# A change to a kernel

A Trainium2 kernel in raw Bass for eight cores. Each change is traced through the code before it is run; then its result is given, and at the end why.

## The inputs

From the reference program:

~~~python
kernel_name = 'mk_prb_d2_jaxref_r8_d1d3a8'
~~~

The reference program's inputs, by name, type and shape, before any split over the cores:

~~~text
L0_attn_x: float32 [4, 1024, 128]
L0_attn_WQ: float32 [128, 128]
L0_attn_WK: float32 [128, 128]
L0_attn_WO: float32 [128, 128]
L0_attn_Winv: float32 [128, 128]
L0_attn_U_b: float32 [128, 64]
L0_attn_V_b: float32 [128, 64]
L0_attn_W_b: float32 [128, 64]
L0_attn_bias_b: float32 [128]
L0_attn_U_t: float32 [128, 64]
L0_attn_V_t: float32 [128, 64]
L0_attn_W_t: float32 [128, 64]
L0_attn_X_t: float32 [128, 64]
L0_attn_bias_t: float32 [128]
L0_attn_alpha_bi: float32 []
L0_attn_alpha_tri: float32 []
L0_ffn_W1: float32 [8, 128, 512]
L0_ffn_b1: float32 [8, 512]
L0_ffn_W2: float32 [8, 256, 128]
L0_ffn_b2: float32 [8, 128]
L0_ffn_Wr: float32 [128, 8]
L0_ffn_br: float32 [8]
L1_attn_c_attn_w: float32 [128, 384]
L1_attn_c_attn_b: float32 [384]
L1_attn_c_proj_w: float32 [128, 128]
L1_attn_c_proj_b: float32 [128]
L1_ffn_w_freq_real: float32 [128, 128]
L1_ffn_w_freq_imag: float32 [128, 128]
L1_ffn_bias: float32 [128]
~~~

## The kernel

This version passes the check below. Parts that the changes do not touch are left out, as marked.

~~~python
from contextlib import ExitStack
import numpy as np
import concourse.bass as bass
from concourse import mybir
F32 = mybir.dt.float32
F32R = mybir.dt.float32r
ALU = mybir.AluOpType
ACT = mybir.ActivationFunctionType
AX = mybir.AxisListType
B, T, D, R = 4, 1024, 128, 64
E, HF = 8, 256
NH, HD = 16, 8
ST = 4
MASK = -10000.0
FAR = -1.0e38
EPS = 1e-5
N_CORES = 8
HALVES = N_CORES // B
P = 128
OWN = T // HALVES
NO = OWN // P
NG = OWN // ST
NTL = NO + 1
TOK = NTL * P
NX = NO + ST
CHUNKS = ((0, 3), (3, 5))
R_AT = (4, 2)
WARM = (23, 2)
LN2_AT = 5
QK_AT = E - 1
X2B = (6, 3)
SCALE = float(np.float32(1) / np.sqrt(np.float32(HD)))
LN1 = (slice(0, 3), slice(3, NX))
KW = 2 * NG + P
HG = 4
GH = NH // HG
KQ = 3 * HD
KM = KQ + 2
KC = TOK + NG
KO = 26
KB = 28
PARTS = ("own", "other", "local")
EARLY = dict(ident=P, Wr=E, br=E, desc=E, flag=1, nflag=1, otherm=1, low=2)
# ... lines 44 to 46 left out
def columns(pack):
    at, out = 0, {}
    for name, n in pack.items():
        out[name] = slice(at, at + n)
        at += n
    return out, at
class Chain:
    def __init__(self, eng, sem):
        self.eng, self.sem, self.n = eng, sem, 0
    def __call__(self, ins):
        self.n += 1
        ins.then_inc(self.sem, 1)
        self.eng.wait_ge(self.sem, self.n)
PAIRS = NO // 2
UNITS = HG * PAIRS
PW = 2 * P
MID = CHUNKS[0][1] * P
PIECES = [[("Q", 0, MID), ("K", 0, MID), ("K", MID, TOK), ("Q", MID, OWN)],
          [("Q", 0, MID), ("K", 0, MID), ("K", MID, TOK), ("Q", MID, OWN)],
         [("Q", 0, MID), ("K", 0, MID), ("K", MID, TOK), ("Q", MID, OWN)],
         [("K", 0, OWN), ("K", OWN, TOK), ("Q", 0, OWN)]]
MISC = "VYKMU"
MB = 6
LEAD_MB = (6, 7, 6, 7, 4, 5, 6, 7, 4, 5, 4, 7, 5, 6, 4)
AB = (0, 1, 2)
SB = (3, 4, 5)
FB = (0, 1)
OB = 7
V_SLOTS = (((2, 5),), ((5, 6), (0, 2)))
EARLY_STEPS = [("K", 0, 0), ("K", 0, 1)]
GAP_STEPS = [("V", 0, 0), ("K", 1, 0), ("K", 1, 1), ("K", 2, 0)]
def late_steps():
    steps = [("K", 0, 2), ("V", 0, 1), ("A", 0, 0), ("A", 0, 1), ("K", 0, 3), ("A", 0, 2), ("K", 1, 2), ("A", 0, 3),
             ("K", 1, 3), ("N", 0, 0), ("A", 1, 0), ("K", 2, 1), ("Y", 0, 0), ("M", 0, 0), ("A", 1, 1), ("K", 2, 3)]
    ends = [("K", 2, 2), ("K", 3, 0), ("K", 3, 1), ("K", 3, 2), ("Y", 0, 1)]
    for u in range(UNITS):
        more = u + 1 < UNITS
        steps += [("G", u, 0)]
        steps += [("A", u + 1, 2)] * more
        steps += [("G", u, 1)]
        steps += [("A", u + 1, 3)] * more
        if u:
            steps += [("P", u - 1, i) for i in range(len(PARTS))] + [("O", u - 1, 0)]
        steps += [("N", u + 1, 0)] * more
        if u + 2 < UNITS:
            steps += [("A", u + 2, 0)]
        steps += [("B", u, 0), ("L", u, 0)]
        steps += [("M", u + 1, 0)] * more
        steps += [("T", u - 1, 0)] * (u > 0)
        steps += [("B", u, 1), ("L", u, 1)]
        if u + 2 < UNITS:
            steps += [("A", u + 2, 1)]
        steps += ends[u:u + 1]
    u = UNITS - 1
    return steps + [("U", 0, 0), ("P", u, 0), ("P", u, 1), ("F", 0, 0), ("P", u, 2), ("O", u, 0), ("T", u, 0), ("U", 1, 0),
                    ("F", 1, 0)]
STEPS = late_steps()
ALL_STEPS = EARLY_STEPS + GAP_STEPS + STEPS
PIECE = {step[1:]: n for n, step in enumerate(s for s in ALL_STEPS if s[0] == "K")}
DVE_PIECE = PIECE[0, 2]
def fill_banks():
    steps = sum(kind in MISC for kind, _, _ in ALL_STEPS)
    order = LEAD_MB + (MB,) * (steps - len(LEAD_MB))
    return [(b, order[:n].count(b)) for n, b in enumerate(order)]
def score_fills():
    return {step: 2 * k for k, step in enumerate(s for s in STEPS if s[0] in "GL")}
FILLS = fill_banks()
SCORES = score_fills()
FILL_OF = {step: n for n, step in enumerate(s for s in ALL_STEPS if s[0] in MISC)}
FILLS_OF = {b: sum(f[0] == b for f in FILLS) for b in (4, 5, 6, 7)}
SLOTS = 4
class Walk:
    def run(self, do, steps):
        for step in steps:
            self.step = step
            do(self, *step)
    def fills(self):
        return FILL_OF[self.step]
    def misc(self):
        return FILLS[self.fills()][0]
    def of_bank(self):
        return FILLS[self.fills()][1]
    def piece(self):
        return PIECE[self.step[1:]]
def build(nc, a, out):
    with ExitStack() as ctx:
        def sb(name, shape, dt=F32):
            return ctx.enter_context(nc.sbuf_tensor(name, shape, dt))
        def sem(name):
            return ctx.enter_context(nc.semaphore(name))
        banks = ctx.enter_context(nc.psum_tensor("banks", [P, 8, 512], F32))
        bank = [banks[:, i, :] for i in range(8)]
# ... lines 139 to 158 left out
        KE = 6
# ... lines 160 to 167 left out
        CW = max(hi - lo for lo, hi in CHUNKS) * P
# ... lines 169 to 172 left out
        identr = sb("identr", [P, P], F32R)
        xn2, xn2T = sb("xn2", [P, NTL, D]), sb("xn2T", [P, TOK])
        xn2h, xn2l = sb("xn2h", [P, TOK], F32R), sb("xn2l", [P, TOK], F32R)
        wreph, wrepl = sb("wreph", [P, 2, NH, 32], F32R), sb("wrepl", [P, 2, NH, 32], F32R)
        wrep = w1["wrep"].rearrange("p (k h e) -> p k h e", k=2, h=NH)
        bqs, bl, lowq = sb("bqs", [P, HG]), sb("bl", [P, 2, HG]), sb("lowq", [P, 1])
        aT, G = sb("aT", [P, 2, D]), sb("G", [P, D])
# ... lines 180 to 216 left out
        bb_ready, g_ps, g_sb = sem("bb_ready"), sem("g_ps"), sem("g_sb")
# ... lines 218 to 223 left out
        xn2_ready, xn2_ps, xn2T_ready, xn2l_ready = sem("xn2_ready"), sem("xn2_ps"), sem("xn2T_ready"), sem("xn2l_ready")
        wreph_ready, wrepl_ready, identr_ready = sem("wreph_ready"), sem("wrepl_ready"), sem("identr_ready")
# ... lines 226 to 236 left out
        def sub(c, t):
            return slice((t - CHUNKS[c][0]) * P, (t - CHUNKS[c][0] + 1) * P)
        def strided(lo, hi):
            return slice(TOK + lo // ST, TOK + min(hi, OWN) // ST)
        def every(lo, hi):
            return slice(ST - 1, min(hi, OWN) - lo, ST)
        def converted(piece):
            if piece == DVE_PIECE:
                return k0_ready, 1
            return qk_ready, piece + (piece < DVE_PIECE)
        def last_keys(g):
            return max(PIECE[g, m] for m, v in enumerate(PIECES[g]) if v[0] == "K")
        def values_of(tile, h):
            lo = (tile * NH + h) * (HD + 1)
            return vall[:, lo:lo + 32]
        def pair(p):
            return slice(p * PW, (p + 1) * PW)
        def misc_full(eng, wk):
            eng.wait_ge(m_ps, wk.fills() + 1)
        @block.sync
        def _(sp):
            sp.dma_start(x[:, LN1[0], :], a["x"][:, LN1[0], :]).then_inc(x_in, 16)
            sp.dma_start(x[:, LN1[1], :], a["x"][:, LN1[1], :]).then_inc(xo_in, 16)
            for e in range(E):
                sp.dma_start(experts[:, e, :], a["experts"][e]).then_inc(expert_in[e], 16)
                if e == 1:
                    sp.dma_start(pack0[:, 0:B1], a["pack0"][:, 0:B1]).then_inc(pack0_in, 16)
                if e == 3:
                    sp.dma_start(rcount[:, :], a["rcount"]).then_inc(rcount_in, 16)
            sp.dma_start(pack1[:, :], a["pack1"]).then_inc(pack1_in, 16)
            for i in range(2):
                sp.wait_ge(out_ready, i + 1)
                sp.dma_start(out[:, 2 * i:2 * i + 2, :], x[:, 2 * i:2 * i + 2, :]).then_inc(out_done, 16)
            sp.wait_ge(out_done, 2 * 16)
        @block.scalar
        def _(act):
            S = nc.scalar
# ... lines 274 to 277 left out
            def xn2_out(c):
                act.wait_ge(xn2_ps, c + 1)
                S.activation(xn2h[:, cols[c]], bank[X2B[c]][:, 0:width[c]], ACT.Copy).then_inc(xn2h_ready, 1)
            def xn2T_out(c):
                act.wait_ge(xn2l_ready, c + 1)
                S.activation(xn2T[:, cols[c]], bank[X2B[c]][:, 0:width[c]], ACT.Copy).then_inc(xn2T_ready, 1)
            def high(e):
                act.wait_ge(expert_in[e], 16)
                S.activation(W1h[e], experts[:, e, 0:2 * HF], ACT.Copy).then_inc(w1h_ready, 1)
            def xT_out(c):
                act.wait_ge(xl_ready, c + 1)
                S.activation(xnT[:, cols[c]], bank[6 + c][:, 0:width[c]], ACT.Copy).then_inc(xT_ready, 1)
            def xh_out(c):
                act.wait_ge(xT_ps, c + 1)
                S.activation(xh[:, cols[c]], bank[6 + c][:, 0:width[c]], ACT.Copy).then_inc(xh_ready, 1)
            def layer1(wk, kind, g, i):
                if kind == "K":
                    misc_full(act, wk)
                    side, lo, hi = PIECES[g][i]
                    piece, n = wk.piece(), hi - lo
                    if piece >= SLOTS:
                        act.wait_ge(*converted(piece - SLOTS))
                    act.wait_ge(identr_ready, 4)
                    o = bank[wk.misc()][:, 0:n]
                    if piece == DVE_PIECE:
# ... lines 303 to 308 left out
                    S.activation(hp[piece % SLOTS][:, 0:n], o, ACT.Identity, scale=(lowq[:, :], e_["low"][:, 1:2])[k],
                                 bias=bl[:, k, g:g + 1]).then_inc(hp_ready if piece == DVE_PIECE else m_used[wk.misc()], 1)
                elif kind == "V":
                    misc_full(act, wk)
# ... lines 313 to 321 left out
                elif kind in "GL":
                    for m in range(2):
                        f, r = SCORES[wk.step] + m, 2 * i + m
                        act.wait_ge(s_ps, f + 1)
                        if g >= 2:
                            act.wait_ge(p_used, len(PARTS) * (g - 1))
                        n, at = (2 * PW, 2 * r * PW) if kind == "G" else (PW, (2 * GH + r) * PW)
                        S.activation(pT[:, g % 2, at:at + n], bank[SB[f % 3]][:, 0:n], ACT.Exp).then_inc(p_ready, 1)
                elif kind == "O":
                    act.wait_ge(p_used, len(PARTS) * (g + 1))
                    if g >= 2:
                        act.wait_ge(t_used, g - 1)
# ... lines 334 to 344 left out
            def weights_out():
                act.wait_ge(pack0_in, 16)
                S.activation(bb[:, 0:1], w["bias_b"], ACT.Identity, scale=w["al_bi"], bias=w["bias_b"]).then_inc(bb_ready, 1)
                act.wait_ge(set1_ps, 1)
                S.activation(w["vb"][:, R:2 * R], bank[4][:, 0:R], ACT.Copy)
                S.activation(w["wb"][:, R:2 * R], bank[4][:, R:2 * R], ACT.Copy)
                S.activation(woT[:, :], bank[4][:, 2 * R:2 * R + D], ACT.Copy).then_inc(set1_sb, 1)
                act.wait_ge(bb_ready, 1)
                S.activation(bb[:, 1:2], w["bias_t"], ACT.Identity, scale=w["al_tri"], bias=bb[:, 0:1]).then_inc(bb_ready, 1)
            def others():
                act.wait_ge(ln_ready, 2)
                for t in range(NTL, NX):
                    S.activation(xst[:, t, :], x[:, t, :], ACT.Identity, scale=ln[:, 5, t:t + 1],
                                 bias=ln[:, 6, t:t + 1]).then_inc(xno_ready, 1)
                act.wait_ge(early_in, 16)
                S.activation(identr[:, :], ident, ACT.Copy).then_inc(identr_ready, 1)
            def folded():
                act.wait_ge(set2_ps, 1)
                S.activation(L[:, :], bank[6][:, 0:6 * R], ACT.Copy)
                S.activation(Lh[:, 0:6 * R], bank[6][:, 0:6 * R], ACT.Copy)
                S.activation(Lh[:, 6 * R:7 * R], w["xt"], ACT.Copy)
                S.activation(UB[:, :], bank[6][:, 6 * R:6 * R + D], ACT.Identity, scale=w["al_rows"])
                S.activation(UT, bank[7][0:R, 0:D], ACT.Identity, scale=w["al_tri"][0:R, :])
                S.activation(b2a[0:1, :], bank[7][0:1, D:2 * D], ACT.Copy).then_inc(set2_sb, 1)
            def z_high(c):
                act.wait_ge(z_ready, 2 * c + 1)
                S.activation(zh[:, cols[c]], z[:, cols[c]], ACT.Copy).then_inc(zh_ready, 1)
            def half_difference():
                act.wait_ge(dif_ready, 1)
                S.activation(gs[:, 3, :], gs[:, 2, :], ACT.Tanh, scale=0.5).then_inc(tanh_ready, 1)
            def routing_out():
                act.wait_ge(small_in, 2 * 16)
                act.wait_ge(w9_ps, 1)
                S.activation(w9T[:, 0:512], bank[6][R:R + E + 1, :], ACT.Copy)
                S.activation(w9T[:, 512:TOK], bank[6][R + 32:R + 32 + E + 1, 0:P], ACT.Copy).then_inc(w9T_ready, 1)
            for c in range(2):
                n = width[c]
                for e in range(E):
# ... lines 383 to 416 left out
                    if c == 0 and e == E - 1:
                        act.wait_ge(pack1_in, 16)
                        S.activation(wreph[:, :, :, :], wrep, ACT.Copy).then_inc(wreph_ready, 1)
                        act.wait_ge(mask_ready, 1)
                        S.activation(mloc_r[:, :], mloc[:, :], ACT.Copy).then_inc(identr_ready, 1)
                        S.activation(lowq[:, :], e_["low"][:, 0:1], ACT.Copy, scale=SCALE)
                        S.activation(bl[:, 1, :], w1["bqk"][:, HG:2 * HG], ACT.Identity, scale=e_["low"][:, 1:2])
                        S.activation(bqs[:, :], w1["bqk"][:, 0:HG], ACT.Copy, scale=SCALE).then_inc(identr_ready, 1)
                        act.wait_ge(identr_ready, 3)
                        S.activation(bl[:, 0, :], bqs[:, :], ACT.Identity, scale=e_["low"][:, 0:1]).then_inc(identr_ready, 1)
                    if c == 1 and e == 1:
                        act.wait_ge(rank_ps, 1)
# ... lines 429 to 434 left out
                        S.activation(bvT[:, :], bank[7][:, 0:P], ACT.Copy).then_inc(rows_ready, 1)
                    if c == 1 and e == LN2_AT:
                        xn2_out(0)
                    if c == 1 and e == LN2_AT + 1:
                        xn2T_out(0)
                        act.wait_ge(shift_ps, 1)
                        S.activation(shift[:, :], bank[7][:, 0:D], ACT.Copy).then_inc(shift_sb, 1)
                    if c == 1 and e == QK_AT:
                        wk.run(layer1, EARLY_STEPS)
            S.activation(ln[:, 4, 0:1], ones[:, 0:1], ACT.Exp)
            wk.run(layer1, GAP_STEPS[0:2])
            act.wait_ge(g_ps, 1)
            S.activation(aT[:, :, :], bank[0][:, 0:2 * D].rearrange("p (k n) -> p k n", k=2), ACT.Copy,
                         scale=1.0 / D).then_inc(g_sb, 1)
            xn2_out(1)
            wk.run(layer1, GAP_STEPS[2:3] + STEPS[0:1])
            xn2T_out(1)
            act.wait_ge(g_ps, 2)
            S.activation(G[:, :], bank[1][:, 0:D], ACT.Copy).then_inc(g_sb, 1)
            wk.run(layer1, GAP_STEPS[3:] + STEPS[1:])
        @block.gpsimd
        def _(pool):
            G_ = nc.gpsimd
            link = Chain(pool, g_chain)
            link(G_.memset(power[:, :], -0.5))
            G_.memset(qm[:, :, :].bitcast(F32), 0.0).then_inc(warm_ready, 1)
            G_.memset(ones[:, :], 1.0)
            G_.memset(w9[:, :, 0:1], 1.0).then_inc(g_const, 1)
            def root(t, turn):
                pool.wait_ge(var_ready, turn)
                G_.tensor_tensor(ln[:, 2, t], ln[:, 1, t], power[:, t], ALU.pow).then_inc(root_ready, 1)
            def low(e):
                pool.wait_ge(w1h_ready, e + 1)
                G_.tensor_tensor(W1l[e], experts[:, e, 0:2 * HF], W1h[e].bitcast(F32),
                                 ALU.subtract).then_inc(w1l_ready, 1)
# ... lines 470 to 472 left out
            low(2)
            pool.wait_ge(xn_ready, 2)
            pool.wait_ge(xno_ready, ST - 1)
            G_.tensor_tensor(gsum[:, 0, :], xst[:, NO, :], xst[:, NO + 1, :], ALU.add)
            link(G_.tensor_tensor(gsum[:, 1, :], xst[:, NO + 2, :], xst[:, NO + 3, :], ALU.add))
            G_.tensor_tensor(gsum[:, 2, :], gsum[:, 0, :], gsum[:, 1, :], ALU.add).then_inc(gsum_ready, 1)
            low(3)
            low(4)
            pool.wait_ge(set2_sb, 1)
            G_.tensor_tensor(Ll[:, 0:6 * R], L[:, :], Lh[:, 0:6 * R].bitcast(F32), ALU.subtract)
            G_.tensor_tensor(Ll[:, 6 * R:7 * R], w["xt"], Lh[:, 6 * R:7 * R].bitcast(F32), ALU.subtract).then_inc(Ll_ready, 1)
            def z_low(c):
                pool.wait_ge(zh_ready, c + 1)
                G_.tensor_tensor(zl[:, cols[c]], z[:, cols[c]], zh[:, cols[c]].bitcast(F32), ALU.subtract).then_inc(zl_ready, 1)
            z_low(0)
# ... lines 488 to 491 left out
            def masks_transposed():
                G_.memset(rank[:, :], 0.0)
                G_.memset(pick[:, :, :], 0.0)
                link(G_.memset(mloc[:, :], 0.0))
                pool.wait_ge(early_in, 16)
                for k in range(2):
                    rows = pick[:, k, :].rearrange("p (r e) -> p r e", r=GH)
# ... lines 499 to 512 left out
            def clear():
                link(G_.memset(nm[:, :, :, :, :].bitcast(F32), 0.0))
                link(G_.memset(nm[:, :, :, :, KO].rearrange("p k t r -> p (k t) r").bitcast(F32), 1.0))
                for half in range(2):
                    for t in range(2):
                        last = G_.memset(nm[64 * half:64 * half + 64, :, t, :, KB + 2 * t + half].bitcast(F32), 1.0)
                    link(last)
                G_.memset(vall[:, (2 + NO) * NH * (HD + 1):], 0.0)
                G_.memset(vaug[:, 0:2, :, HD:HD + 1], 1.0)
                pool.wait_ge(twice_ready, 2)
                link(G_.tensor_copy(vaug[:, 2:, :, HD], twice[:, 1:2].unsqueeze(2).broadcast_to([P, NO, NH])))
                pool.sem_inc(mask_ready, 1)
            def masks_clear():
                link(G_.memset(mask1[:, :, :], 0.0))
            def masks_global():
                G_.affine_select(out=mask1[:, :, NG:2 * NG], in_=mask1[:, :, NG:2 * NG], compare_op=ALU.is_ge, fill=MASK,
                                 base=-(ST - 1), pattern=[[P, NO], [-ST, NG]], channel_multiplier=1)
                pool.wait_ge(early_in, 16)
                G_.tensor_tensor(mask1[:, :, 0:NG], ones[:, 0:NO * NG].rearrange("p (t k) -> p t k", t=NO),
                                 e_["otherm"].unsqueeze(2).broadcast_to([P, NO, NG]), ALU.mult)
            def masks_local():
                link(G_.affine_select(out=mask1[:, :, 2 * NG:KW], in_=mask1[:, :, 2 * NG:KW], compare_op=ALU.is_ge,
                                      fill=MASK, base=0, pattern=[[0, NO], [-1, P]], channel_multiplier=1))
                for lo, other in ((0, 64), (64, 0)):
                    last = G_.memset(mask1[lo:lo + 64, :, 2 * NG + other:2 * NG + other + 64], FAR)
                link(last)
                pool.sem_inc(mask_ready, 1)
            def weights_low():
                pool.wait_ge(wreph_ready, 1)
                G_.tensor_tensor(wrepl[:, :, :, :], wrep, wreph[:, :, :, :].bitcast(F32),
                                 ALU.subtract).then_inc(wrepl_ready, 1)
# ... lines 544 to 549 left out
            root(slice(*CHUNKS[0]), 3)
            def layer1(wk, kind, g, i):
                if kind == "K":
                    side, lo, hi = PIECES[g][i]
                    piece, n = wk.piece(), hi - lo
                    if piece == DVE_PIECE:
                        pool.wait_ge(k0_ready, 1)
                    else:
                        halves = kt[piece % SLOTS][:, 0:n], hp[piece % SLOTS][:, 0:n]
                        pool.wait_ge(m_used[wk.misc()], wk.of_bank() + 1)
                        if side == "K" and lo < OWN:
                            at = every(lo, hi)
                            G_.tensor_tensor(ks[g][:, strided(lo, hi)], halves[0][:, at], halves[1][:, at].bitcast(F32),
                                             ALU.subtract)
                        dst = qs[:, g, lo:hi] if side == "Q" else ks[g][:, lo:hi]
                        G_.tensor_tensor(dst, halves[0], halves[1].bitcast(F32), ALU.subtract).then_inc(qk_ready, 1)
                    if piece == last_keys(g):
                        pool.wait_ge(*converted(piece))
                        pool.wait_ge(rows_ready, 1)
                        G_.tensor_tensor(km[:, g, :, :], ks[g][:, OWN:KC].bitcast(F32).unsqueeze(1).broadcast_to([P, 2, PW]),
                                         marks[:, :, :], ALU.add).then_inc(km_ready, 1)
                elif kind == "Y" and i == 1:
                    pool.wait_ge(shift_sb, 1)
                    pool.wait_ge(m_used[wk.misc()], wk.of_bank() + 1)
                    G_.tensor_tensor(x[:, 0:NO, :], x[:, 0:NO, :], shift[:, :].unsqueeze(1).broadcast_to([P, NO, D]),
                                     ALU.add).then_inc(shifted, 1)
            wk = Walk()
            wk.run(layer1, EARLY_STEPS)
            root(slice(*CHUNKS[1]), 4)
            wk.run(layer1, GAP_STEPS + STEPS)
        @block.vector
        def _(dve):
            link = Chain(dve, d_chain)
            V = nc.vector
            def variance(t):
                for k in range(t.start, t.stop):
                    last = V.bn_aggr(moments[:, k, :], stats[:, k, :])
                link(last)
                V.tensor_scalar(ln[:, 1, t], moments[:, t, 1], EPS, None, ALU.add).then_inc(var_ready, 1)
            def inverse_sd(t, turn):
                mean = moments[:, t, 0]
                var, r, s0, rstd, nmr = (ln[:, k, t] for k in (1, 2, 3, 5, 6))
                dve.wait_ge(root_ready, turn)
                link(V.tensor_tensor(s0, r, r, ALU.mult))
                link(V.scalar_tensor_tensor(out=s0, in0=s0, scalar=-0.5, in1=var, op0=ALU.mult, op1=ALU.mult))
                link(V.scalar_tensor_tensor(out=rstd, in0=s0, scalar=1.5, in1=r, op0=ALU.add, op1=ALU.mult))
                if turn == 2:
                    link(V.scalar_tensor_tensor(out=nmr, in0=mean, scalar=-1.0, in1=rstd, op0=ALU.mult, op1=ALU.mult))
            def normalise(dst, t):
                return V.tensor_scalar(dst[:, t, :], x[:, t, :], moments[:, t, 0:1], ln[:, 5, t:t + 1],
                                       ALU.subtract, ALU.mult)
            def statistics(lo, hi):
                for t in range(lo, hi):
                    last = V.bn_stats(stats[:, t, :], x[:, t, :])
                return last
            def normalise1(c):
                inverse_sd(LN1[c], c + 1)
                dve.sem_inc(ln_ready, 1)
                for t in range(*CHUNKS[c]):
                    last = normalise(xst, t)
                last.then_inc(xn_ready, 1)
            def x_low(c):
                dve.wait_ge(xh_ready, c + 1)
                V.tensor_tensor(xl[:, cols[c]], bank[6 + c][:, 0:width[c]], xh[:, cols[c]].bitcast(F32),
                                ALU.subtract).then_inc(xl_ready, 1)
# ... lines 615 to 626 left out
            def best_one():
                dve.wait_ge(lg_ps, 2)
                dve.wait_ge(early_in, 16)
                link(V.tensor_tensor(lg[:, :, :], bank[5][:, 3 * D:3 * D + NTL * E].rearrange("p (t e) -> p t e", t=NTL),
                                     e_["br"].unsqueeze(1).broadcast_to(wide), ALU.add))
                dve.sem_inc(lg_used, 1)
                top(lg[:, :, :], gt[:, 0, :, :], gs[:, 0, :], gs[:, 3, :])
            def second_best():
                link(V.scalar_tensor_tensor(out=gt[:, 1, :, :], in0=gt[:, 0, :, :], scalar=-3.0e38, in1=lg[:, :, :],
                                            op0=ALU.mult, op1=ALU.add))
                top(gt[:, 1, :, :], gt[:, 2, :, :], gs[:, 1, :], gs[:, 3, :])
                V.tensor_tensor(gs[:, 2, :], gs[:, 1, :], gs[:, 0, :], ALU.subtract).then_inc(dif_ready, 1)
            wide = [P, NTL, E]
            def top(logits, hot, best, tmp):
                link(V.tensor_reduce(best, logits, AX.X, ALU.max))
                link(V.tensor_tensor(hot, logits, best.unsqueeze(2).broadcast_to(wide), ALU.is_equal))
                link(V.tensor_tensor(hot, hot, e_["desc"].unsqueeze(1).broadcast_to(wide), ALU.mult))
                link(V.tensor_reduce(tmp, hot, AX.X, ALU.max))
                link(V.tensor_tensor(hot, hot, tmp.unsqueeze(2).broadcast_to(wide), ALU.is_equal))
            def running_sums():
                dve.wait_ge(g_const, 1)
                for c in range(2):
                    lo, hi = cols[c].start, min(cols[c].stop, OWN)
                    dve.wait_ge(xT_ready, c + 1)
                    link(V.tensor_tensor_scan(zs[:, lo:hi], ones[:, lo:hi], xnT[:, lo:hi], zs[:, lo - 1:lo] if lo else 0.0,
                                              ALU.mult, ALU.add))
                V.tensor_tensor(carry[:, 1:2], zs[:, OWN - 1:OWN], e_["nflag"], ALU.mult)
            def others_sums():
                dve.wait_ge(gT_ps, 1)
                link(V.tensor_tensor_scan(zs[:, OWN:TOK], ones[:, 0:NG], bank[7][:, 3 * D:4 * D], 0.0, ALU.mult, ALU.add))
                link(V.tensor_tensor(carry[:, 0:1], zs[:, TOK - 1:TOK], e_["flag"], ALU.mult))
            def running_means():
                dve.wait_ge(rcount_in, 16)
                for k, part in ((0, slice(0, MID)), (0, slice(MID, OWN)), (1, slice(OWN, TOK))):
                    V.scalar_tensor_tensor(out=z[:, part], in0=zs[:, part], scalar=carry[:, k:k + 1], in1=rcount[:, part],
                                           op0=ALU.add, op1=ALU.mult).then_inc(z_ready, 1)
            def routing():
                dve.wait_ge(tanh_ready, 1)
                V.tensor_scalar(gs[:, 0, :], gs[:, 3, :], -0.5, 0.5, ALU.mult, ALU.add)
                link(V.tensor_scalar(gs[:, 1, :], gs[:, 3, :], 0.5, 0.5, ALU.mult, ALU.add))
                V.tensor_tensor(gt[:, 0, :, :], gt[:, 0, :, :], gs[:, 0, :].unsqueeze(2).broadcast_to(wide), ALU.mult)
                link(V.tensor_tensor(gt[:, 2, :, :], gt[:, 2, :, :], gs[:, 1, :].unsqueeze(2).broadcast_to(wide), ALU.mult))
                V.tensor_tensor(w9[:, :, 1:E + 1], gt[:, 0, :, :], gt[:, 2, :, :], ALU.add).then_inc(w9_ready, 1)
            def statistics2(c, lo, hi):
                dve.wait_ge(y_used, c * E + E)
                return statistics(lo, hi)
            def normalise2(c):
                for t in range(*CHUNKS[c]):
                    last = normalise(xn2, t)
                last.then_inc(xn2_ready, 1)
            def tokens_low(c):
                dve.wait_ge(xn2h_ready, c + 1)
                V.tensor_tensor(xn2l[:, cols[c]], bank[X2B[c]][:, 0:width[c]], xn2h[:, cols[c]].bitcast(F32),
                                ALU.subtract).then_inc(xn2l_ready, 1)
            def weigh(c, e):
                k = c * E + e
                dve.wait_ge(w9_ready, 1)
                dve.wait_ge(y_ps, k + 1)
                if k:
                    dve.wait_ge(y_used, k)
                for t in range(*CHUNKS[c]):
                    last = V.scalar_tensor_tensor(out=x[:, t, :], in0=bank[4 + e % 2][:, sub(c, t)],
                                                  scalar=w9[:, t, e + 1:e + 2], in1=x[:, t, :],
                                                  op0=ALU.mult, op1=ALU.add)
                last.then_inc(y_used, 1)
# ... lines 692 to 752 left out
            weigh(1, E - 1)
            def layer1(wk, kind, g, i):
                if kind == "K" and wk.piece() == DVE_PIECE:
                    side, lo, hi = PIECES[g][i]
# ... lines 757 to 815 left out
            wk = Walk()
            wk.run(layer1, EARLY_STEPS)
            link(statistics2(1, *CHUNKS[1]))
            variance(slice(*CHUNKS[1]))
            inverse_sd(slice(*CHUNKS[1]), 4)
            normalise2(1)
            tokens_low(1)
            wk.run(layer1, STEPS)
        @block.tensor
        def _(pe):
            def mm(o, l, r_, first=True, last=True, **k):
                return pe.matmul(o, l, r_, start=first, stop=last, **k)
            cos, sin, nsin = (w1["dft"][:, k * D:(k + 1) * D] for k in range(3))
            real, imag = (w1["wf"][:, k * D:(k + 1) * D] for k in range(2))
            def transposes1(c):
                pe.wait_ge(xn_ready, c + 1)
                for t in range(*CHUNKS[c]):
                    last = pe.transpose(bank[6 + c][:, sub(c, t)], xst[:, t, :], ident)
                last.then_inc(xT_ps, 1)
            def warm_up(n):
                for _ in range(n):
                    mm(bank[3], qm[:, 0, 0:P], qm[:, :, :])
            pe.wait_ge(warm_ready, 1)
            warm_up(WARM[0])
            pe.wait_ge(early_in, 16)
            transposes1(0)
            warm_up(WARM[1])
            def inverses():
                pe.wait_ge(pack0_in, 16)
                mm(bank[4][:, 0:R], w["Winv"], w["wb"][:, 0:R])
                mm(bank[4][:, R:2 * R], w["Winv"], w["vb"][:, 0:R])
                pe.transpose(bank[4][:, 2 * R:2 * R + D], w["WO"], ident).then_inc(set1_ps, 1)
            def logits(c):
                pe.wait_ge(xT_ready, c + 1)
                for t in range(*CHUNKS[c]):
                    last = mm(bank[5][:, 3 * D + t * E:3 * D + (t + 1) * E], xnT[:, t * P:(t + 1) * P], e_["Wr"])
                last.then_inc(lg_ps, 1)
            def folded():
                pe.wait_ge(xl_ready, 2)
                pe.wait_ge(set1_sb, 1)
                pe.wait_ge(bb_ready, 2)
                mm(bank[6][:, 0:3 * R], w["WQ"], w["vb"])
                mm(bank[6][:, 3 * R:6 * R], w["WK"], w["wb"])
                mm(bank[6][:, 6 * R:6 * R + D], w["ub"], woT[:, :])
                mm(bank[7][0:R, 0:D], w["ut"], woT[:, :])
                mm(bank[7][0:1, D:2 * D], bb[:, 1:2], woT[:, :]).then_inc(set2_ps, 1)
            def others_sum():
                pe.wait_ge(gsum_ready, 1)
                pe.wait_ge(set2_sb, 1)
                pe.transpose(bank[7][:, 3 * D:4 * D], gsum[:, 2, :], ident).then_inc(gT_ps, 1)
            def hidden(c, e):
                n = width[c]
                pe.wait_ge(*((w1l1_ready, 1) if e == 1 else (w1l_ready, e + 1 - (e > 1))))
                for j in range(2):
                    u = c * 2 * E + 2 * e + j
                    if u >= 2:
                        pe.wait_ge(h_used, u - 1)
                    for half in range(2):
                        o, hcols = bank[2 * (u % 2) + half][:, 0:n], slice(half * HF + j * P, half * HF + (j + 1) * P)
                        mm(o, W1h[e][:, hcols], xh[:, cols[c]], True, False)
                        mm(o, W1l[e][:, hcols], xh[:, cols[c]], False, False)
                    pe.wait_ge(xl_ready, c + 1)
# ... lines 878 to 883 left out
            def down(c, e):
                lo, hi = CHUNKS[c]
                pe.wait_ge(h_used, c * 2 * E + 2 * e + 2)
                if c * E + e >= 2:
                    pe.wait_ge(y_used, c * E + e - 1)
                for t in range(lo, hi):
                    for j in range(2):
                        last = mm(bank[4 + e % 2][:, sub(c, t)], actT[:, e % 2, j, sub(c, t)],
                                  experts[:, e, 2 * HF + j * D:2 * HF + (j + 1) * D], j == 0, j == 1)
                last.then_inc(y_ps, 1)
            def transposes2(c):
                pe.wait_ge(xn2_ready, c + 1)
                if c == 0:
                    pe.wait_ge(r_act, 4)
                for t in range(*CHUNKS[c]):
                    last = pe.transpose(bank[X2B[c]][:, sub(c, t)], xn2[:, t, :], ident)
                last.then_inc(xn2_ps, 1)
            def layer1(wk, kind, g, i):
                heads, p = g // PAIRS, g % PAIRS
                tiles = [slice(k * P, (k + 1) * P) for k in range(NO)]
                if kind in MISC:
                    if wk.of_bank():
                        pe.wait_ge(m_used[wk.misc()], wk.of_bank())
                    elif wk.misc() in SB:
                        pe.wait_ge(y_used, 2 * E)
                    o = bank[wk.misc()]
                if kind == "K":
                    side, lo, hi = PIECES[g][i]
                    k, n = "QK".index(side), hi - lo
                    wh, wl = (v[:, k, GH * g:GH * (g + 1), :].rearrange("p h e -> p (h e)") for v in (wreph, wrepl))
                    chunk = 1 if hi <= 3 * P else 2
                    pe.wait_ge(xn2h_ready, chunk)
                    mm(o[:, 0:n], wh, xn2h[:, lo:hi], True, False)
                    mm(o[:, 0:n], wl, xn2h[:, lo:hi], False, False)
                    pe.wait_ge(xn2l_ready, chunk)
                    mm(o[:, 0:n], wh, xn2l[:, lo:hi], False, True).then_inc(m_ps, 1)
                elif kind == "V":
                    pe.wait_ge(xn2T_ready, i + 1)
                    rows = [xn2T[:, s] for s in tiles]
                    rows = rows[0:3] if i == 0 else [rows[3], xn2T[:, ST - 1:OWN:ST], xn2T[:, OWN:TOK]]
                    for k, row in enumerate(rows):
                        last = mm(o[:, tiles[k]], row, w1["wv"])
                    last.then_inc(m_ps, 1)
                    values.append((m_used[wk.misc()], wk.of_bank() + 1))
                elif kind == "A":
                    n = 4 * g + i
                    if n % (4 * PAIRS) == 0:
                        for m, (side, lo, hi) in enumerate(PIECES[heads]):
                            if side == "K":
                                pe.wait_ge(*converted(PIECE[heads, m]))
                    tile = 2 * p + i // 2
                    for m, (side, lo, hi) in enumerate(PIECES[heads]):
                        if i % 2 == 0 and side == "Q" and lo <= tile * P < hi:
                            pe.wait_ge(*converted(PIECE[heads, m]))
                    if n == 0:
                        pe.wait_ge(g_sb, 2)
                    if n:
                        pe.wait_ge(a_used, 2 * n - 1)
                    for k, (keys, at) in enumerate(((slice(OWN, KC), slice(0, 2 * NG)), (tiles[tile], slice(2 * NG, KW)))):
                        for m in range(2):
                            r = 2 * (i % 2) + m
                            rows = slice(32 * r, 32 * r + 32)
                            last = mm(bank[AB[(2 * n + m) % 3]][:, at], qs[rows, heads, tiles[tile]], ks[heads][rows, keys],
                                      k == 0, k == 1, skip_group_check=True)
                    last.then_inc(a_ps, 1)
                elif kind == "M":
                    pe.wait_ge(n_ready, g + 1)
                    for t in range(2):
                        last = mm(o[:, tiles[t]], nm[:, g % 2, t, :, :].rearrange("p r e -> p (r e)"), identr[:, :])
                    last.then_inc(m_ps, 1)
                elif kind in "GB":
                    f = SCORES["G" if kind == "G" else "L", g, i]
                    if f == 0:
                        pe.wait_ge(xn2T_ready, 2)
                        for b in SB[1:]:
                            pe.wait_ge(m_used[b], FILLS_OF[b])
                    else:
                        pe.wait_ge(p_ready, f - 1)
                    two = [bank[SB[(f + m) % 3]] for m in range(2)]
                    if kind == "B":
                        for m in range(2):
                            mm(two[m][:, 0:PW].rearrange("p (t k) -> p t k", t=2), identr[:, :],
                               mloc_r[:, :].unsqueeze(1).broadcast_to([P, 2, P]), True, False, skip_group_check=True)
                    else:
                        pe.wait_ge(qm_ready, g + 1)
                        pe.wait_ge(km_ready, heads + 1)
                        for k in (1, 0):
                            for m in range(2):
                                rows = slice(32 * (2 * i + m), 32 * (2 * i + m) + 32)
                                last = mm(two[m][:, (1 - k) * PW:(2 - k) * PW], km[rows, heads, p, k * NG:(k + 1) * NG],
                                          qm[rows, g % 2, :], k == 1, k == 0, skip_group_check=True)
                                if k == 0:
                                    last.then_inc(s_ps, 1)
                elif kind == "L":
                    f = SCORES[wk.step]
                    for t in range(2):
                        for m in range(2):
                            rows = slice(32 * (2 * i + m), 32 * (2 * i + m) + 32)
                            last = mm(bank[SB[(f + m) % 3]][:, tiles[t]], ks[heads][rows, tiles[2 * p + t]],
                                      qm[rows, g % 2, tiles[t]], False, t == 1, skip_group_check=True)
                            if t == 1:
                                last.then_inc(s_ps, 1)
                elif kind == "P":
                    local = PARTS[i] == "local"
                    pe.wait_ge(p_ready, SCORES["L" if local else "G", g, 1] + 2)
                    if g == 0 and i == 0:
                        pe.wait_ge(m_used[OB], FILLS_OF[OB])
                        for v in values:
                            pe.wait_ge(*v)
                    if i == 0 and g:
                        pe.wait_ge(on_ready, g)
                        pe.wait_ge(t_used, g)
                    for t in range(2 if local else 1):
                        for r in range(GH):
                            rows, h = slice(32 * r, 32 * r + 32), GH * heads + r
# ... lines 999 to 1012 left out
                elif kind == "Y":
                    lo, hi = CHUNKS[0] if i == 0 else (CHUNKS[1][0], NO)
                    if i == 0:
                        pe.wait_ge(g_sb, 2)
                    pe.wait_ge(xn2T_ready, i + 1)
                    for t in range(lo, hi):
# ... lines 1019 to 1032 left out
            def project(o, at, high, low):
                mm(o, Lh[:, at:at + 2 * R], high, True, False)
                mm(o, Ll[:, at:at + 2 * R], high, False, False)
                mm(o, Lh[:, at:at + 2 * R], low, False, True).then_inc(r_ps, 1)
            values, turned, wk = [], {}, Walk()
            for c, (lo, hi) in enumerate(CHUNKS):
                n, xc, zc = width[c], (xh[:, cols[c]], xl[:, cols[c]]), (zh[:, cols[c]], zl[:, cols[c]])
                pe.wait_ge(xh_ready, c + 1)
                for e in range(E):
# ... lines 1042 to 1069 left out
                    if e == R_AT[c] + 2:
# ... lines 1071 to 1073 left out
                        for t in range(lo, hi):
                            s = sub(c, t)
                            mm(bank[7][:, s], sB[:, s], UB[:, :], True, False)
                            last = mm(bank[7][:, s], triw[:, t * P:(t + 1) * P], UTb[:, :], False, True)
                        last.then_inc(r_ps, 1)
                    if c == 1 and e == QK_AT:
# ... lines 1080 to 1082 left out
                        pe.wait_ge(shift_sb, 1)
                        wk.run(layer1, EARLY_STEPS)
                    if c == 0 and e == 1:
                        pe.wait_ge(set1_sb, 1)
# ... lines 1087 to 1089 left out
                    if e or c:
                        down(*((c, e - 1) if e else (0, E - 1)))
                    if c == 1 and e == 0:
                        pe.wait_ge(pack1_in, 16)
                        pe.wait_ge(rank_ready, 1)
                        pe.wait_ge(w9T_ready, 1)
                        pe.wait_ge(r_dve, 4)
                        mm(bank[6][:, 0:P + 1], pick[:, 0, :], rank[:, :])
                        mm(bank[6][:, PW:PW + P], pick[:, 1, :], rank[:, 0:P])
                        pe.transpose(bank[7][:, 0:P], w1["bv"], ident).then_inc(rank_ps, 1)
                    if c == 1 and e == LN2_AT:
                        pe.wait_ge(r_dve, 8)
                        mm(bank[7][:, 0:D], ones[0:2, 0:P], bias2[:, 0:D], True, False)
                        mm(bank[7][:, 0:D], bvT[:, :], w1["cproj"], False, True).then_inc(shift_ps, 1)
                    if c == 1 and e == LN2_AT:
                        transposes2(0)
            def fold_frequencies():
                mm(bank[0][:, 0:D], real, cos, True, False)
                mm(bank[0][:, 0:D], imag, sin, False, True)
                mm(bank[0][:, D:2 * D], imag, cos, True, False)
                mm(bank[0][:, D:2 * D], real, nsin, False, True).then_inc(g_ps, 1)
            def unfold_frequencies():
                pe.wait_ge(g_sb, 1)
                mm(bank[1][:, 0:D], aT[:, 0, :], cos, True, False)
                mm(bank[1][:, 0:D], aT[:, 1, :], nsin, False, True).then_inc(g_ps, 1)
            down(1, E - 1)
            wk.run(layer1, GAP_STEPS[0:2])
            fold_frequencies()
            wk.run(layer1, GAP_STEPS[2:])
            unfold_frequencies()
            transposes2(1)
            pe.wait_ge(identr_ready, 3)
            wk.run(layer1, STEPS)
def constants(half):
    k = np.arange(P)
    low = np.zeros((P, 2))
    low[:, 0] = k % 32 // HD == 2
    low[:, 1] = k % 32 // HD == 1
    angle = 2.0 * np.pi * ((k[:, None] * k[None, :]) % D) / D
    own = 1.0 / (half * OWN + np.arange(1, OWN + 1))
    other = 1.0 / ((1 - half) * OWN + ST * np.arange(1, NG + 1))
    made = dict(ident=np.eye(P), desc=np.tile(np.arange(E, 0, -1), (P, 1)), flag=np.full((P, 1), half),
                nflag=np.full((P, 1), 1 - half), otherm=np.full((P, 1), 0.0 if half else MASK), low=low,
                dft=np.concatenate([np.cos(angle), np.sin(angle), -np.sin(angle)], 1),
                rcount=np.tile(np.concatenate([own, other]), (P, 1)))
    return {n: np.ascontiguousarray(v, np.float32) for n, v in made.items()}
def spread(v):
    v = v.reshape(v.shape[:-1] + (NH, HD))
    hole = np.zeros(v.shape[:-1] + (32 - KQ,), np.float32)
    return np.concatenate([v, v, v, hole], -1)
def kernel(**inputs):
# ... lines 1141 to 1147 left out
    def rows(v, n=1):
        return np.broadcast_to(np.asarray(v).reshape(1, -1), (P, np.asarray(v).size))
    def join(pack, parts):
        got = [np.asarray(parts[n], np.float32).reshape(P, -1) for n in pack]
        assert [g.shape[1] for g in got] == list(pack.values())
        return np.ascontiguousarray(np.concatenate(got, 1))
# ... lines 1154 to 1167 left out
    bias2 = np.stack([np.tile(l1["c_proj_b"], 2), np.tile(sp["bias"], 2)])
# ... lines 1169 to 1181 left out
    args = {n[:-5]: nc.dram_tensor(n, v.shape, mybir.dt.from_np(v.dtype), kind="ExternalInput").ap()
            for n, v in maps[0].items()}
    out = nc.dram_tensor("out_dram", (P, NO, D), F32, kind="ExternalOutput").ap()
# ... lines 1185 to 1192 left out
~~~

## The check

Each version is built for the chip and then run in the instruction-level simulator with its race detector on. The run must end, and the outputs must be finite and agree with the reference within bounds. A version can fail by a data race, a semaphore race, a deadlock, NaN or inf, wrong values, a read of memory that it has not written, or a refusal by the build. The simulator fills memory that was never written with NaN and refuses most reads of bytes that still belong to an earlier tile. The race detector takes semaphore waits and drains, with what follows from them, as order. Queue order serves between TensorE's matmuls and transposes, except in the row-tile case below; on another engine it does not order a compute instruction's write after an earlier compute instruction's read, whatever the distance. It also counts as data races, when nothing orders them, two engines on one PSUM bank and 32-partition quadrant, reads included; two matmuls from different row tiles of one tiling mode into one bank and quadrant; and two Pool instructions in which different Q7 cores both read or both write the same 16 partitions, the cores being counted from each operand's start partition. A wait on an engine's compute instruction covers its earlier compute instructions. Most reads of SBUF or PSUM bytes last written under another tensor's name are refused, padding included.

## Change 1, to the kernel above

~~~diff
--- before.py
+++ after.py
@@ -26,6 +26,7 @@
 CHUNKS = ((0, 3), (3, 5))
 R_AT = (4, 2)
 WARM = (23, 2)
+BUSY = (4, 2, 4, 1)
 LN2_AT = 5
 QK_AT = E - 1
 X2B = (6, 3)
@@ -76,17 +77,18 @@
 EARLY_STEPS = [("K", 0, 0), ("K", 0, 1)]
 GAP_STEPS = [("V", 0, 0), ("K", 1, 0), ("K", 1, 1), ("K", 2, 0)]
 def late_steps():
-    steps = [("K", 0, 2), ("V", 0, 1), ("A", 0, 0), ("A", 0, 1), ("K", 0, 3), ("A", 0, 2), ("K", 1, 2), ("A", 0, 3),
-             ("K", 1, 3), ("N", 0, 0), ("A", 1, 0), ("K", 2, 1), ("Y", 0, 0), ("M", 0, 0), ("A", 1, 1), ("K", 2, 3)]
-    ends = [("K", 2, 2), ("K", 3, 0), ("K", 3, 1), ("K", 3, 2), ("Y", 0, 1)]
+    steps = [("K", 0, 2), ("A", 0, 0), ("A", 0, 1), ("V", 0, 1), ("A", 0, 2), ("K", 0, 3), ("A", 0, 3), ("K", 1, 2),
+             ("N", 0, 0), ("A", 1, 0), ("K", 1, 3), ("M", 0, 0), ("K", 2, 1), ("A", 1, 1), ("Y", 0, 0)]
+    ends = [("K", 2, 3), ("K", 2, 2), ("K", 3, 0), ("K", 3, 1), ("K", 3, 2), ("Y", 0, 1)]
     for u in range(UNITS):
         more = u + 1 < UNITS
         steps += [("G", u, 0)]
         steps += [("A", u + 1, 2)] * more
+        steps += [("P", u - 1, 0)] * (u > 0)
         steps += [("G", u, 1)]
         steps += [("A", u + 1, 3)] * more
         if u:
-            steps += [("P", u - 1, i) for i in range(len(PARTS))] + [("O", u - 1, 0)]
+            steps += [("P", u - 1, 1), ("P", u - 1, 2), ("O", u - 1, 0)]
         steps += [("N", u + 1, 0)] * more
         if u + 2 < UNITS:
             steps += [("A", u + 2, 0)]
@@ -444,14 +446,14 @@
             S.activation(ln[:, 4, 0:1], ones[:, 0:1], ACT.Exp)
             wk.run(layer1, GAP_STEPS[0:2])
             act.wait_ge(g_ps, 1)
-            S.activation(aT[:, :, :], bank[0][:, 0:2 * D].rearrange("p (k n) -> p k n", k=2), ACT.Copy,
+            S.activation(aT[:, :, :], bank[2][:, 0:2 * D].rearrange("p (k n) -> p k n", k=2), ACT.Copy,
                          scale=1.0 / D).then_inc(g_sb, 1)
             xn2_out(1)
-            wk.run(layer1, GAP_STEPS[2:3] + STEPS[0:1])
+            wk.run(layer1, STEPS[0:1])
             xn2T_out(1)
             act.wait_ge(g_ps, 2)
-            S.activation(G[:, :], bank[1][:, 0:D], ACT.Copy).then_inc(g_sb, 1)
-            wk.run(layer1, GAP_STEPS[3:] + STEPS[1:])
+            S.activation(G[:, :], bank[2][:, 2 * D:3 * D], ACT.Copy).then_inc(g_sb, 1)
+            wk.run(layer1, GAP_STEPS[2:] + STEPS[1:])
         @block.gpsimd
         def _(pool):
             G_ = nc.gpsimd
@@ -576,6 +578,7 @@
             wk = Walk()
             wk.run(layer1, EARLY_STEPS)
             root(slice(*CHUNKS[1]), 4)
+            pool.wait_ge(xn2_ready, 2)
             wk.run(layer1, GAP_STEPS + STEPS)
         @block.vector
         def _(dve):
@@ -840,6 +843,9 @@
             pe.wait_ge(early_in, 16)
             transposes1(0)
             warm_up(WARM[1])
+            def busy(n, b):
+                for _ in range(n):
+                    mm(bank[b], identr[:, :], wreph[:, 0, :, :].rearrange("p h e -> p (h e)"))
             def inverses():
                 pe.wait_ge(pack0_in, 16)
                 mm(bank[4][:, 0:R], w["Winv"], w["wb"][:, 0:R])
@@ -935,10 +941,12 @@
                     for m, (side, lo, hi) in enumerate(PIECES[heads]):
                         if i % 2 == 0 and side == "Q" and lo <= tile * P < hi:
                             pe.wait_ge(*converted(PIECE[heads, m]))
-                    if n == 0:
+                    if n == 1:
                         pe.wait_ge(g_sb, 2)
                     if n:
                         pe.wait_ge(a_used, 2 * n - 1)
+                    if 0 < n < 6:
+                        busy(BUSY[3], AB[2 * n % 3])
                     for k, (keys, at) in enumerate(((slice(OWN, KC), slice(0, 2 * NG)), (tiles[tile], slice(2 * NG, KW)))):
                         for m in range(2):
                             r = 2 * (i % 2) + m
@@ -965,6 +973,9 @@
                             mm(two[m][:, 0:PW].rearrange("p (t k) -> p t k", t=2), identr[:, :],
                                mloc_r[:, :].unsqueeze(1).broadcast_to([P, 2, P]), True, False, skip_group_check=True)
                     else:
+                        if i == 0:
+                            for m in range(2):
+                                busy(BUSY[3], SB[(f + m) % 3])
                         pe.wait_ge(qm_ready, g + 1)
                         pe.wait_ge(km_ready, heads + 1)
                         for k in (1, 0):
@@ -1104,22 +1115,26 @@
                     if c == 1 and e == LN2_AT:
                         transposes2(0)
             def fold_frequencies():
-                mm(bank[0][:, 0:D], real, cos, True, False)
-                mm(bank[0][:, 0:D], imag, sin, False, True)
-                mm(bank[0][:, D:2 * D], imag, cos, True, False)
-                mm(bank[0][:, D:2 * D], real, nsin, False, True).then_inc(g_ps, 1)
+                mm(bank[2][:, 0:D], real, cos, True, False)
+                mm(bank[2][:, 0:D], imag, sin, False, True)
+                mm(bank[2][:, D:2 * D], imag, cos, True, False)
+                mm(bank[2][:, D:2 * D], real, nsin, False, True).then_inc(g_ps, 1)
             def unfold_frequencies():
                 pe.wait_ge(g_sb, 1)
-                mm(bank[1][:, 0:D], aT[:, 0, :], cos, True, False)
-                mm(bank[1][:, 0:D], aT[:, 1, :], nsin, False, True).then_inc(g_ps, 1)
+                mm(bank[2][:, 2 * D:3 * D], aT[:, 0, :], cos, True, False)
+                mm(bank[2][:, 2 * D:3 * D], aT[:, 1, :], nsin, False, True).then_inc(g_ps, 1)
             down(1, E - 1)
             wk.run(layer1, GAP_STEPS[0:2])
             fold_frequencies()
             wk.run(layer1, GAP_STEPS[2:])
             unfold_frequencies()
+            pe.wait_ge(identr_ready, 3)
+            busy(BUSY[0], 1)
             transposes2(1)
-            pe.wait_ge(identr_ready, 3)
-            wk.run(layer1, STEPS)
+            busy(BUSY[1], 1)
+            wk.run(layer1, STEPS[0:1])
+            busy(BUSY[2], 1)
+            wk.run(layer1, STEPS[1:])
 def constants(half):
     k = np.arange(P)
     low = np.zeros((P, 2))
~~~

### Trace

1. Hunks in order.
 - `BUSY = (4, 2, 4, 1)`: new constant.
 - `late_steps`: pre-loop list reordered; ("K", 2, 3) moves from it to the head of `ends`; P part 0 moves ahead of ("G", u, 1). This feeds PIECE, FILLS, SCORES, FILL_OF and FILLS_OF.
 - Scalar tail: aT and G are read from bank 2 (columns 0:2D and 2D:3D) instead of banks 0 and 1; GAP_STEPS[2] moves behind the G copy.
 - Pool: `pool.wait_ge(xn2_ready, 2)` before the gap steps.
 - PE: `busy(n, b)` reads identr and wreph and writes a whole bank.
 - PE step A: the g_sb wait moves from n == 0 to n == 1; one busy matmul for 0 < n < 6.
 - PE step G, i == 0: one busy matmul into each of its two score banks.
 - PE tail: fold and unfold go to bank 2; the identr_ready wait moves up; busy matmuls go into bank 1.

2. Is `busy` legal? identr is [P, P] F32R. `wreph[:, 0, :, :]` flattens to 16 * 32 = 512 contiguous F32R columns, and `bank[b]` is [P, 512] fp32, which is one bank. The Trainium skill caps one matmul at one 2 KiB bank, so it fits exactly. Legal.

3. Are its operands written? The identr copy carries increment 1 of identr_ready, mloc_r carries 2 and bqs carries 3, all on Scalar. The wreph copy is issued just before mloc_r. `pe.wait_ge(identr_ready, 3)` stands before the first busy and covers the earlier Scalar instructions. Those lie in c == 0, e == 7, so the earlier wait cannot close a cycle with the PE tail.

4. Is bank 1 free for busy(BUSY[0..2], 1)? Its last writer is `hidden` with u = 30 (banks 0 and 1). `down(1, E - 1)` waits h_used at 8 * 2 + 14 + 2 = 32. The unfold no longer uses bank 1, and A n = 0 follows in the PE queue. Free, as far as printed; part of `hidden` is left out.

5. Bank 2: fold writes 0:2D, Scalar reads it after g_ps 1, and `pe.wait_ge(g_sb, 1)` precedes the unfold. Scalar reads 2D:3D after g_ps 2. The first A entries are n = 0: AB[0], AB[1] = banks 0, 1; n = 1: AB[2], AB[0] = banks 2, 0. So only n = 1 touches bank 2, and it waits g_sb 2. The moved wait matches the moved bank.

6. Busy in A: n = 1 writes AB[2] = bank 2 after g_sb 2. n = 2 writes AB[4 % 3] = bank 1 after a_used 3, which covers entries 0, 1, 2, and bank 1's last entry is 1. n = 5 writes AB[10 % 3] = bank 1 after a_used 9, covering entry 7, its last user. For has_written, the following k == 0 matmul starts a group. The Trainium skill says that clears the whole bank's bits on the written quadrants, so the local columns written without start still overwrite. Values survive.

7. Scalar order: does moving K(1, 1) behind xn2T_out(1) block anything? K pieces number K00 = 0, K01 = 1, K10 = 2, K11 = 3, K20 = 4, K02 = 5, so DVE_PIECE = 5. Scalar at K02 waits converted(1) = qk_ready 2, which Pool reaches in EARLY_STEPS. On PE, K11 takes fill 4 (bank 4) and K20 fill 5 (bank 5), both first fills that wait only y_used 16. K02 takes fill 6 (bank 6, of_bank 2), fed by K00 and V00, both drained before. No cycle here.

8. Pool's new wait: xn2_ready 2 comes from normalise2(1), which needs root turn 4. `root(slice(*CHUNKS[1]), 4)` stands before the wait. Closed.

9. Fill banks after the reorder. LEAD_MB is unchanged, with 15 entries: 6,7,6,7,4,5,6,7,4,5,4,7,5,6,4. Steps of MISC kinds in ALL_STEPS order:
 - early: K00 → 0, K01 → 1;
 - gap: V00 → 2, K10 → 3, K11 → 4, K20 → 5;
 - before the loop: K02 → 6, V01 → 7, K03 → 8, K12 → 9, K13 → 10, M00 → 11, K21 → 12, Y00 → 13.
 That is 14 fills, where the former list had nine pre-loop ones (K23 the last) and 15 in all. So which step takes entry 14, bank 4?

10. Loop at u = 0, with NO = 4, PAIRS = 2, UNITS = 8: G00, A12, G01, A13, N10, A20, B00, L00, then ("M", 1, 0). M(1, 0) is the next MISC step, so it is fill 14 and gets bank 4. K23 comes after it as fill 15, bank 6.

11. Bank 4 is also a score bank: `SB = (3, 4, 5)`. At G(0, 0), f = 0, PE runs
 `for b in SB[1:]: pe.wait_ge(m_used[b], FILLS_OF[b])`.
 FILLS_OF[4] counts bank 4 in FILLS: indices 4, 8, 10 and 14, so 4. Before G(0, 0) PE has issued only three of them: K11, K03, K13. Can m_used[4] still reach 4?

12. For K, the printed Scalar line gives one increment of `m_used[wk.misc()]` per piece, and the DVE_PIECE, K02, is in bank 6. So K11, K03 and K13 give 1, 2, 3. The fourth must come from emptying M(1, 0), whose consumers' lines are partly left out. But `misc_full` and PE's own protocol, `pe.wait_ge(m_used[wk.misc()], wk.of_bank())`, count one increment per fill. M(1, 0) is issued by the same PE queue eight steps after G(0, 0), behind this wait. The Trainium skill names an unsatisfiable semaphore wait as a kernel-level cause of a hang. PE stops here with m_used[4] = 3 against 4.

13. Does the wait on bank 5 add anything? Its fills are 5, 9, 12 (K20, K12, K21), all before G(0, 0), so that one is met. Only bank 4 is short. In the former list fill 14 was K23, ahead of G(0, 0), so the count was reachable there.

14. Remaining places: busy in G at f = 0 would write banks 3 and 4 after the stuck wait and is never reached. At f = 8 it would write banks 5 and 3 after p_ready 7, which covers entries 5 and 6, their last users. P(u - 1, 0) earlier in the unit waits p_ready for scores already issued. Neither comes before the stop.

15. Weighing: the bank 2 move, the busy matmuls and the Scalar and Pool reorderings close on printed waits. Moving K(2, 3) into `ends` leaves LEAD_MB one entry too long, so bank 4's fourth fill falls to M(1, 0), behind the PE wait that needs it emptied. This holds on every schedule. No earlier race shows in the printed lines. The forecast is a hang of PE at G(0, 0), with Scalar and the other engines waiting behind it.

Verdict before the run: it deadlocks (chance of passing: 4 in 100).

### Result

The version deadlocked.

~~~text
DeadlockException: Deadlock detected!
simulate(): machine quiescent with 28 timeline(s) still parked — deadlock:
  core 0 I-1065: parked on SemWait { wait: SyncWait { sync_type: semaphore, id: 189, ant_name: Some("a_ps"), wait_mode: sem_ge_imm, wait_value: Some(7), wait_reg: None }, receive_overhead_ns: 7 }
  core 0 I-1899: parked on SemWait { wait: SyncWait { sync_type: semaphore, id: 179, ant_name: Some("m_used4"), wait_mode: sem_ge_imm, wait_value: Some(4), wait_reg: None }, receive_overhead_ns: 12 }
  core 0 I-321: parked on SemWait { wait: SyncWait { sync_type: semaphore, id: 195, ant_name: Some("s_ps"), wait_mode: sem_ge_imm, wait_value: Some(1), wait_reg: None }, receive_overhead_ns: 8 }
[cut]
~~~

## Trying a fix

Steps 9 to 12 found it: I-1899, on m_used4 for 4, is PE's wait at G(0, 0). Moving ("K", 2, 3) also delays K(3, 2) beyond A(6, 0), which needs it. Restoring K(2, 3) before the loop cures both; trimming LEAD_MB cures only the first.

~~~diff
--- before.py
+++ after.py
@@ -79,6 +79,6 @@
 def late_steps():
     steps = [("K", 0, 2), ("A", 0, 0), ("A", 0, 1), ("V", 0, 1), ("A", 0, 2), ("K", 0, 3), ("A", 0, 3), ("K", 1, 2),
-             ("N", 0, 0), ("A", 1, 0), ("K", 1, 3), ("M", 0, 0), ("K", 2, 1), ("A", 1, 1), ("Y", 0, 0)]
-    ends = [("K", 2, 3), ("K", 2, 2), ("K", 3, 0), ("K", 3, 1), ("K", 3, 2), ("Y", 0, 1)]
+             ("N", 0, 0), ("A", 1, 0), ("K", 1, 3), ("M", 0, 0), ("K", 2, 1), ("A", 1, 1), ("Y", 0, 0), ("K", 2, 3)]
+    ends = [("K", 2, 2), ("K", 3, 0), ("K", 3, 1), ("K", 3, 2), ("Y", 0, 1)]
     for u in range(UNITS):
         more = u + 1 < UNITS
~~~

Fill 14 becomes K(2, 3) in bank 4, ahead of G(0, 0), so m_used[4] reaches 4. M(1, 0) becomes fill 15 in bank 6. K(3, 2) returns to the end of unit 3, before A(6, 0) in unit 4. Piece numbers keep their former order. The risk is a race that the deadlock hid, in the busy matmuls or the earlier P part, whose consumers are partly left out. The printed waits cover both, so a pass is more likely than not. Chance of passing: 80 in 100.

The patched version passed the check.

The pass confirms that restoring `("K", 2, 3)` before the loop cures the hang. It does not test the stop at `("A", 6, 0)` or a shorter `LEAD_MB` alone. The patched version was not run on a chip. No wait is added, but the patch gives up the change's move of that piece into `ends`, and so its place at the end of unit 0 and the delay by one unit of each step after it in that list. "The printed waits cover both" rested partly on left-out consumers, as the forecast says.

## Why change 1 failed

The deciding rule comes from the code: a wait for a bank's total fill count needs all those fills ahead of it on PE's own queue, and likewise a wait for a converted piece needs that piece's matmuls issued earlier. Before the change the list order protected both. No instruction ahead of the wait can supply the missing count, so a chip would hang too.

The trace in hindsight. Steps 9 to 12 decided it; their counts hold. Step 5, "only n = 1 touches bank 2", is false as worded: n = 2 uses banks 1 and 2. Step 7, "wait only y_used 16", is false: K(1,1) and K(2,0) also wait `xn2h_ready` and `xn2l_ready`. Missed: `("K", 3, 2)` moves from unit 3 to unit 4, behind `("A", 6, 0)`, which needs it; the patched version has it back in unit 3. Step 4 rested partly on left-out `hidden` lines, step 3 on the left-out call of `others` (the identr copy stands there, not in the printed c == 0, e == 7 block as step 3 has it), and step 12 on left-out M consumers. The first run settles only the stop at G(0,0). The patched version's pass covers the bank 2 move, the busy matmuls and the earlier P part together, none of them alone; the second stop follows from the code and was never reached.

To carry over. When steps are reordered under a positional bank list, renumber the fills and check that each wait of the engine that issues the fills on a bank's total fill count has all those fills ahead of it on that engine's queue. Check likewise that every delayed piece is issued before the step on the same queue that waits for its conversion.
